# A change to a kernel

A Trainium2 kernel in raw Bass. Each change is traced through the code before it is run; then its result is given, and at the end why.

## The inputs

From the reference program:

~~~python
kernel_name = 'mk_seq_postln_d1_jaxref_r8_0e5d3e'
~~~

The reference program's inputs, by name, type and shape:

~~~text
L0_attn_x: float32 [4, 512, 128]
L0_attn_wq: float32 [128, 128]
L0_attn_wk: float32 [128, 128]
L0_attn_wv: float32 [128, 128]
L0_attn_wgq: float32 [128, 64]
L0_attn_wgk: float32 [128, 64]
L0_attn_wgv: float32 [128, 64]
L0_attn_r_out_w: float32 [64, 128]
L0_attn_gate_local_w: float32 [16, 8]
L0_attn_gate_remote_w: float32 [16, 8]
L0_attn_w_out: float32 [128, 128]
L0_ffn_W1: float32 [8, 128, 512]
L0_ffn_b1: float32 [8, 512]
L0_ffn_W2: float32 [8, 512, 128]
L0_ffn_b2: float32 [8, 128]
~~~

## The kernel

This version passes the check below. Parts that the changes do not touch are left out, as marked.

~~~python
from contextlib import ExitStack
import concourse.bass as bass
from concourse import mybir
ALU = mybir.AluOpType
ACT = mybir.ActivationFunctionType
AX = mybir.AxisListType
F32 = mybir.dt.float32
BF16 = mybir.dt.bfloat16
I32 = mybir.dt.int32
U32 = mybir.dt.uint32
P = 128
NEG = -1.0e30
ROUND = 12582912.0
def bass_windowed_latent_attention_hash_moe(
    nc, x, wq, wk, wv, wgq, wgk, wgv, r_out_w, gate_l, gate_r, w_out, W1, b1, W2, b2, out, seg,
):
    NB, S, D = x.shape
    H, HD = gate_l.shape
    LD = wgq.shape[1]
    LH = LD // HD
    W = 32
    NL = 64
    CH = S // NL
    E, _, F = W1.shape
    FC = F // P
    KT_ = S // P
    T = NB * KT_
    BLK = P // W
    HP = H // 2
    LP = LH // 2
    PW = 2 * HD + 2
    SCALE = float(HD) ** -0.5
    EPS = 1e-5
    SEG = seg.shape[0] // E
    BA = FC // 2
    RING = 4
    XW = D + 1
    with ExitStack() as ctx:
        def sb(name, shape, dt=F32):
            return ctx.enter_context(nc.sbuf_tensor(name, shape, dt))
        def bank(name, dt=F32):
            return ctx.enter_context(nc.psum_tensor(name, [P, 512], dt))
        def sem(name):
            return ctx.enter_context(nc.semaphore(name))
        x_tok = sb("x_tok", [P, T, D])
        wq_s, wk_s, wv_s, wout_s = (sb(n, [P, P]) for n in ("wq_s", "wk_s", "wv_s", "wout_s"))
        wgq_s, wgk_s = (sb(n, [P, P]) for n in ("wgq_s", "wgk_s"))
        wgv_s = sb("wgv_s", [P, LD])
        rout_s = sb("rout_s", [P, P])
        gcol = sb("gcol", [P, 2])
        ident = sb("ident", [P, P])
        warm = sb("warm", [1, 1])
        half = sb("half", [P, 2])
        blk16 = sb("blk16", [P, H])
        slot4 = sb("slot4", [P, 4])
        group4 = sb("group4", [P, 4])
        gmat = sb("gmat", [P, 2 * H])
        sel_l = sb("sel_l", [P, P], BF16)
        neg_l = sb("neg_l", [P, 2, 2 * W], BF16)
        sel_r = sb("sel_r", [P, P], BF16)
        neg_r = sb("neg_r", [P, KT_, NL], BF16)
        xT = sb("xT", [P, 2, W + S])
        KT = sb("KT", [P, 2, S])
        QT = sb("QT", [P, 2, S])
        Kx = sb("Kx", [P, 2, 4, W + S])
        Qg = sb("Qg", [P, 2, 4, S])
        xp = sb("xp", [P, 2, NL])
        GQT = sb("GQT", [P, 2, S])
        GKs = sb("GKs", [P, 2, NL])
        GKx = sb("GKx", [P, 2, LH, NL])
        GVx = sb("GVx", [P, 2, LP, PW])
        gex = sb("gex", [P, 2, KT_, 2 * H])
        gat = sb("gat", [P, 2, KT_, 2 * H])
        Vx = sb("Vx", [P, 2, BLK, HP, PW])
        Pr = sb("Pr", [P, 2, 3, 512])
        PTs = sb("PTs", [P, 3, 4, P])
        mx = sb("mx", [P, 3, 8])
        rs = sb("rs", [P, 2, HP + LP, 2])
        grs = sb("grs", [P, 2, H])
        loc = sb("loc", [P, 2, D])
        rem = sb("rem", [P, 2, P])
        remT = sb("remT", [P, P])
        att0 = sb("att0", [P, D])
        att = sb("att", [P, D])
# ... lines 85 to 90 left out
        before = sb("before", [P, P], BF16)
# ... lines 92 to 106 left out
        Z = E
        tiles = sb("tiles", [1, 4, Z + E + 1])
# ... lines 109 to 127 left out
        idx = sb("idx", [P, 1], U32)
        bS = [bank(f"bS{j}") for j in range(3)]
        bT = [bank(f"bT{j}") for j in range(2)]
        bV = bank("bV")
        bJ = bank("bJ")
        bL = bank("bL")
        rT, rM, aT, wO = (bL[:, i * P:(i + 1) * P] for i in range(4))
        bA, bB, bX, bY, bC = bS[0], bS[1], bS[2], bV, bT[0]
        x_in = [sem(f"x_in{b}") for b in range(NB)]
        wk_in, wq_in, wgq_in, wg_in, wv_in, wo_in, g_in = (
            sem(n) for n in ("wk_in", "wq_in", "wgq_in", "wg_in", "wv_in", "wo_in", "g_in"))
        gmat_ok = sem("gmat_ok")
        ident_ok = sem("ident_ok")
        heads_ok = sem("heads_ok")
        masks_ok = sem("masks_ok")
        vconst_ok = sem("vconst_ok")
        pj_ready = sem("pj_ready")
        pj_free = sem("pj_free")
        kx_done = sem("kx_done")
        qg_done = sem("qg_done")
        gk_done = sem("gk_done")
        xp_done = sem("xp_done")
        gat_done = sem("gat_done")
        scores = sem("scores")
        shifted = sem("shifted")
        exped = sem("exped")
        turned = sem("turned")
        turned_out = sem("turned_out")
        pv_done = sem("pv_done")
        normed = sem("normed")
        remT_up = sem("remT_up")
        remT_out = sem("remT_out")
        rem_up = sem("rem_up")
        gated = sem("gated")
        attT_up = sem("attT_up")
        attT_out = sem("attT_out")
        proj_up = sem("proj_up")
        summed = sem("summed")
        stats = sem("stats")
        ln_done = sem("ln_done")
        rstd_ok = sem("rstd_ok")
        dve_step = sem("dve_step")
        pool_step = sem("pool_step")
# ... lines 171 to 199 left out
        idx_ok = sem("idx_ok")
        chunks = [range(b * KT_, (b + 1) * KT_) for b in range(NB - 1)] + [range(T - KT_, T - 2), range(T - 2, T)]
        def others(t):
            b, k = divmod(t, KT_)
            u = []
            if b + 1 < NB:
                u += {0: [("xT", b + 1), ("K", b + 1)], 1: [("Q", b + 1), ("GQ", b + 1)], 2: [("G", b + 1)], 3: []}[k]
            if k == 0 and 2 <= b <= NB:
                u.append(("R", b - 2))
            if t == T + 2:
                u.append(("R", NB - 1))
            if t == 2:
                u.append(("B", 0))
            return u
        first_uses = [(n, 0) for n in ("xT", "K", "Q")]
        early_uses = [(n, 0) for n in ("GQ", "G")]
        pj = {}
        for use in (first_uses + [("V", 0)] + early_uses + others(0)
                    + [u for t in range(1, T + 3) for u in [("V", t)] * (t < T) + others(t)] + [("R", NB)]):
            pj[use] = len(pj)
        early_bank = {("K", 0): bT[0], ("Q", 0): bT[1], ("GQ", 0): bV, ("G", 0): bL}
        block = ctx.enter_context(nc.Block())
        def load_table(eng, tab, entries, ready, most):
            eng.wait_ge(ready, 1)
            return [eng.value_load(tab[0:1, i:i + 1], min_val=0, max_val=most) for i in entries]
        def expand(eng, dst, src, mask, n):
            return eng.tensor_tensor(
                dst, src.unsqueeze(1).to_broadcast([src.shape[0], n, src.shape[1]]),
                mask.unsqueeze(2).to_broadcast([src.shape[0], n, src.shape[1]]), ALU.mult)
        def ahead(eng, *sems, by=1):
            for s in sems:
                eng.sem_inc(s, by)
        @block.sync
        def _(sp):
            xr = x.rearrange("b (k p) d -> b p k d", p=P)
            def load_x(b):
                sp.dma_start(x_tok[:, b * KT_:(b + 1) * KT_, :], xr[b]).then_inc(x_in[b], 16)
# ... lines 237 to 244 left out
            sp.dma_start(b1r[:], b1.rearrange("e (c p) -> (e c) p", p=P)).then_inc(b_in, 16)
            for b in range(2, NB):
                load_x(b)
            sp.wait_ge(pad_ok, 1)
            sp.dma_start(seg.rearrange("(e s) w -> s e w", e=E)[0:P, :, :],
                         padrows[:].unsqueeze(1).to_broadcast([P, E, XW])).then_inc(padded, 16)
            for b in range(NB):
                sp.wait_ge(x_in[b], 16)
            sp.dma_start(b2r[:].rearrange("p e d -> p (e d)"),
# ... lines 254 to 259 left out
            def load(row, k):
                sp.dma_start(xs[:], seg[bass.ds(row, P), :]).then_inc(tile_in, 16)
                sp.dma_start(xk[:, bass.ds((k % RING) * XW, XW)], seg[bass.ds(row, P), :]).then_inc(kept, 16)
# ... lines 263 to 272 left out
                                            skip_runtime_bounds_check_because="rows of no token precede a group's"), k)
            sp.wait_ge(xT_up, first[E] + 1)
            sp.dma_start(xs[:], seg[(E - 1) * SEG:(E - 1) * SEG + P, :]).then_inc(tile_in, 16)
        @block.gpsimd
        def _(pool):
            count = [0]
            def link(ins):
                count[0] += 1
                ins.then_inc(pool_step, 1)
                pool.wait_ge(pool_step, count[0])
            def keep(v, base, pattern, mult, fill=0.0):
                link(nc.gpsimd.affine_select(out=v, in_=v, compare_op=ALU.is_ge, fill=fill, base=base,
                                             pattern=pattern, channel_multiplier=mult))
            link(nc.gpsimd.memset(ident[:], 0.0))
            nc.gpsimd.affine_select(out=ident[:], in_=ident[:], compare_op=ALU.not_equal, fill=1.0, base=0,
                                    pattern=[[-1, P]], channel_multiplier=1).then_inc(ident_ok, 1)
            nc.gpsimd.memset(half[:, 0:1], -0.5)
            nc.gpsimd.memset(half[:, 1:2], EPS)
            nc.gpsimd.memset(group4[:], 1.0)
            link(nc.gpsimd.memset(blk16[:], 1.0))
            keep(blk16[:], 0, [[-HD, H]], 1)
            keep(blk16[:], HD - 1, [[HD, H]], -1)
            link(nc.gpsimd.tensor_tensor(slot4[:], blk16[:, 0:4], blk16[:, 4:8], ALU.add))
            link(nc.gpsimd.tensor_tensor(slot4[:], slot4[:], blk16[:, 8:12], ALU.add))
            link(nc.gpsimd.tensor_tensor(slot4[:], slot4[:], blk16[:, 12:16], ALU.add))
            keep(group4[:], 0, [[-W, 4]], 1)
            nc.gpsimd.affine_select(out=group4[:], in_=group4[:], compare_op=ALU.is_ge, fill=0.0, base=W - 1,
                                    pattern=[[W, 4]], channel_multiplier=-1).then_inc(heads_ok, 1)
            nc.gpsimd.memset(sel_l[:], 0.0)
            link(nc.gpsimd.memset(neg_l[:], 0.0))
            link(nc.gpsimd.memset(neg_l[W:2 * W, 1, 0:W], NEG))
            v = sel_l[0:W, :].rearrange("r (n q) -> r n q", q=W)
            link(nc.gpsimd.affine_select(out=v, in_=v, compare_op=ALU.not_equal, fill=1.0, base=0,
                                         pattern=[[0, BLK], [-1, W]], channel_multiplier=1))
            v = sel_l[W:2 * W, 0:W]
            link(nc.gpsimd.affine_select(out=v, in_=v, compare_op=ALU.not_equal, fill=1.0, base=0,
                                         pattern=[[-1, W]], channel_multiplier=1))
            keep(neg_l[0:W, :, :], -1, [[0, 2], [1, 2 * W]], -1, NEG)
            nc.gpsimd.affine_select(out=neg_l[0:W, :, :], in_=neg_l[0:W, :, :], compare_op=ALU.is_ge, fill=NEG, base=W,
                                    pattern=[[0, 2], [-1, 2 * W]], channel_multiplier=1).then_inc(masks_ok, 1)
            def latent_masks():
                nc.gpsimd.memset(neg_r[:], 0.0)
                link(nc.gpsimd.memset(sel_r[:], 0.0))
                link(nc.gpsimd.memset(sel_r[0:P // CH, :], 1.0))
                keep(sel_r[0:P // CH, :], 0, [[1, P]], -CH)
                keep(sel_r[0:P // CH, :], CH - 1, [[-1, P]], CH)
                nc.gpsimd.affine_select(
                    out=neg_r[0:P // CH, :, :], in_=neg_r[0:P // CH, :, :], compare_op=ALU.is_ge, fill=NEG, base=0,
                    pattern=[[P // CH, KT_], [-1, NL]], channel_multiplier=1).then_inc(masks_ok, 1)
            def routing_constants():
                nc.gpsimd.memset(ones[:], 1.0)
                link(nc.gpsimd.memset(before[:], 1.0))
                keep(before[:], -1, [[1, P]], -1)
                link(nc.gpsimd.memset(padrows[:], 0.0))
                nc.gpsimd.iota(padrows[:, D:XW].bitcast(I32), pattern=[[0, 1]], base=T * P,
                               channel_multiplier=0).then_inc(pad_ok, 1)
                link(nc.gpsimd.iota(eint[:, 0:E], pattern=[[SEG, E]], base=P, channel_multiplier=0))
                link(nc.gpsimd.iota(eint[:, E:], pattern=[[1, E]], base=-3 * E, channel_multiplier=0))
                link(nc.gpsimd.tensor_copy(efl[:], eint[:]))
                link(nc.gpsimd.tensor_copy(nextrow[:], efl[:, 0:E]))
                link(nc.gpsimd.iota(x1[:, :, D].bitcast(I32), pattern=[[P, T]], base=0, channel_multiplier=1))
            def gate_columns():
                pool.wait_ge(g_in, 32)
                for q in range(2):
                    nc.gpsimd.tensor_scalar(gmat[:, q * H:(q + 1) * H], blk16[:], gcol[:, q:q + 1], None,
                                            ALU.mult).then_inc(gmat_ok, 1)
            def expand_k(b):
                pool.wait_ge(pj_free, pj[("K", b)] + 1)
                expand(nc.gpsimd, Kx[:, b % 2, :, W:], KT[:, b % 2, :], slot4[:], 4).then_inc(kx_done, 1)
            def expand_q(b):
                pool.wait_ge(pj_free, pj[("Q", b)] + 1)
                expand(nc.gpsimd, Qg[:, b % 2, :, :], QT[:, b % 2, :], group4[:], 4).then_inc(qg_done, 1)
            def expand_gk(b):
                pool.wait_ge(pj_free, pj[("G", b)] + 1)
                expand(nc.gpsimd, GKx[:, b % 2, :, :], GKs[:, b % 2, :], blk16[:, 0:LH], LH).then_inc(gk_done, 1)
            def layernorm(t):
                q = t % 2
                pool.wait_ge(stats, t + 1)
                link(nc.gpsimd.tensor_scalar(rstd[:, q, :], mv[:, q, 1:2], EPS, None, ALU.add))
                ins = nc.gpsimd.tensor_tensor(rstd[:, q, :], rstd[:, q, :], half[:, 0:1], ALU.pow)
                if t == T - 1:
                    ins.then_inc(rstd_ok, 1)
                    return
                link(ins)
                nc.gpsimd.tensor_scalar(x1[:, t, 0:D], y[:, q, :], mv[:, q, 0:1], rstd[:, q, :],
                                        ALU.subtract, ALU.mult).then_inc(ln_done, 1)
            def scatter(c):
                pool.wait_ge(placed, c + 1)
                if c == 0:
                    pool.wait_ge(padded, 16)
                for t in chunks[c]:
                    pool.wait_ge(ln_done, t + 1)
                    nc.gpsimd.indirect_dma_start(seg, bass.IndirectOffsetOnAxis(ap=pos[:, t:t + 1], axis=0),
                                                 x1[:, t, :], None).then_inc(scattered, 16)
            pool.wait_ge(pj_free, pj[("Q", 0)] + 1)
            expand(nc.gpsimd, Qg[:, 0, :, 0:P], QT[:, 0, 0:P], group4[:], 4).then_inc(qg_done, 1)
            latent_masks()
            gate_columns()
            expand_gk(0)
            expand(nc.gpsimd, Qg[:, 0, :, P:], QT[:, 0, P:], group4[:], 4).then_inc(qg_done, 1)
            routing_constants()
            for t in range(T + 3):
                b, k = divmod(t, KT_)
                if t >= 3:
                    layernorm(t - 3)
                if b + 1 < NB and k < 3:
                    (expand_k, expand_q, expand_gk)[k](b + 1)
                if t == 1:
                    pool.wait_ge(b2_in, 16)
                    nc.gpsimd.tensor_tensor(b2s[:, 0:E - 1, :], b2r[:, 0:E - 1, :], b2r[:, 1:E, :],
                                            ALU.add).then_inc(b2_ok, 1)
                    nc.gpsimd.tensor_tensor(b2s[:, E - 1, :], b2r[:, E - 1, :], b2r[:, 0, :], ALU.add).then_inc(b2_ok, 1)
                if k == 0 and 2 <= b <= NB:
                    scatter(b - 2)
            scatter(NB - 1)
            scatter(NB)
            ahead(pool, idx_ok, rs1, rs2, by=RING)
            first = [0] + load_table(pool, tile_table, range(1, E + 1), table_ok, T + E)
            def store(rows):
                nc.gpsimd.indirect_dma_start(
                    out.rearrange("b s d -> (b s) d"), bass.IndirectOffsetOnAxis(ap=idx[:], axis=0), rows, None,
                    bounds_check=T * P - 1, oob_is_err=False).then_inc(out_in, 16)
            link(nc.gpsimd.tensor_copy(idx[:], padrows[:, D:XW].bitcast(U32)))
            store(padrows[:, 0:D])
            pool.wait_ge(out_in, 16)
            store(padrows[:, 0:D])
            for e in range(E):
                with pool.Fori(first[e], first[e + 1]) as k:
                    pool.wait_ge(bn2, k + 1)
                    nc.gpsimd.tensor_tensor(rstd2[:], mv2[:, 1:2], half[:, 1:2], ALU.add).then_inc(rs1, 1)
                    pool.wait_ge(rs1, k + 1 + RING)
                    nc.gpsimd.tensor_tensor(rstd2[:], rstd2[:], half[:, 0:1], ALU.pow).then_inc(rs2, 1)
                    pool.wait_ge(out_in, k * 16 + 32)
                    nc.gpsimd.tensor_copy(idx[:], xk[:, bass.ds((k % RING) * XW + D, 1)].bitcast(U32)).then_inc(idx_ok, 1)
                    pool.wait_ge(table_ok, 1)
                    pool.wait_ge(idx_ok, k + 1 + RING)
                    pool.wait_ge(yo_ok, k + 1 + RING)
                    store(yo[:])
            pool.wait_ge(table_ok, 1)
            pool.wait_ge(out_in, first[E] * 16 + 32)
        @block.scalar
        def _(act):
            act.dma_start(wk_s[:], wk).then_inc(wk_in, 16)
            act.dma_start(wq_s[:], wq).then_inc(wq_in, 16)
            def take(use):
                kind, n = use
                act.wait_ge(pj_ready, pj[use] + 1)
                q = n % 2
                src = early_bank.get(use, bJ)
                if kind == "xT":
                    i = nc.scalar.copy(xT[:, q, W:], src[:])
                elif kind == "K":
                    i = nc.scalar.copy(KT[:, q, :], src[:])
                elif kind == "Q":
                    i = nc.scalar.copy(QT[:, q, :], src[:])
                elif kind == "GQ":
                    i = nc.scalar.copy(GQT[:, q, :], src[:])
                elif kind == "B":
                    i = nc.scalar.copy(b1c[:], bJ[:, 0:E * FC])
                elif kind == "R":
                    if n >= 1:
                        act.wait_ge(placed, n)
                    m = (len(chunks[n]) + 1) * E
                    i = nc.scalar.copy(ranks[:].rearrange("p k e -> p (k e)")[:, 0:m], bJ[:, 0:m])
                elif kind == "V":
                    if n >= 2:
                        act.wait_ge(pv_done, 3 * (n - 1))
                    for c in range(2):
                        h = slice(64 * c, 64 * c + 64)
                        i = nc.scalar.copy(Vx[h, q, :, :, c * HD:(c + 1) * HD],
                                           bJ[h, 0:BLK * D // 2].rearrange("p (n a d) -> p n a d", n=BLK, d=HD))
                else:
                    nc.scalar.mul(GKs[:, q, :], src[:, 0:NL], 1.0 / CH)
                    for c in range(2):
# ... lines 447 to 450 left out
                    i = nc.scalar.activation(gex[:, q, :, :],
                                             src[:, P:P + KT_ * 2 * H].rearrange("p (k g) -> p k g", k=KT_),
                                             ACT.Exp, scale=-1.0)
                i.then_inc(pj_free, 1)
            def exp(t, j):
                act.wait_ge(shifted, 3 * t + j + 1)
                v = Pr[:, t % 2, j, :]
                nc.scalar.activation(v, v, ACT.Exp, scale=SCALE).then_inc(exped, 1)
            def turned_copy(t, j):
                u = 3 * t + j
                act.wait_ge(turned, u + 1)
                if t >= 1:
                    act.wait_ge(pv_done, u - 2)
                nc.scalar.copy(PTs[:, j, :, :], bT[u % 2][:].rearrange("p (c q) -> p c q", c=4)).then_inc(turned_out, 1)
# ... lines 465 to 469 left out
            for t in range(T + 3):
# ... lines 471 to 476 left out
                if t < T:
                    take(("V", t))
                    for use in early_uses if t == 0 else []:
                        take(use)
                    exp(t, 0)
# ... lines 482 to 490 left out
                if t < T:
                    exp(t, 2)
            take(("R", NB))
            ahead(act, relu_a)
            first = [0] + load_table(act, tile_table, range(1, E + 1), table_ok, T + E)
# ... lines 496 to 508 left out
        def _(dve):
            count = [0]
            def link(ins):
                count[0] += 1
                ins.then_inc(dve_step, 1)
                dve.wait_ge(dve_step, count[0])
# ... lines 515 to 520 left out
            for c in range(2):
                h = slice(64 * c, 64 * c + 64)
                nc.vector.memset(Vx[h, :, :, :, 2 * HD + c:2 * HD + c + 1], 1.0)
                last = nc.vector.memset(GVx[h, :, :, 2 * HD + c:2 * HD + c + 1], 1.0)
            last.then_inc(vconst_ok, 1)
            def pooled(b):
                dve.wait_ge(pj_free, pj[("xT", b)] + 1)
                nc.vector.tensor_reduce(xp[:, b % 2, :], xT[:, b % 2, W:].rearrange("p (n c) -> p n c", c=CH),
                                        AX.X, ALU.add).then_inc(xp_done, 1)
            def gates(b):
                dve.wait_ge(pj_free, pj[("G", b)] + 1)
                g = gat[:, b % 2, :, :]
                link(nc.vector.tensor_scalar(g, gex[:, b % 2, :, :], 1.0, None, ALU.add))
                link(nc.vector.reciprocal(g, g))
            def shift(t, j):
                u = 3 * t + j
                dve.wait_ge(scores, u + 1)
                s = bS[j][:].rearrange("p (h k) -> p h k", h=8)
                link(nc.vector.tensor_reduce(mx[:, j, :], s, AX.X, ALU.max))
                if t >= 2:
                    dve.wait_ge(turned, u - 5)
                nc.vector.tensor_tensor(Pr[:, t % 2, j, :].rearrange("p (h k) -> p h k", h=8), s,
                                        mx[:, j, :].unsqueeze(2).to_broadcast([P, 8, 2 * W]),
                                        ALU.subtract).then_inc(shifted, 1)
            def normalise(t):
                q, b, k = t % 2, t // KT_, t % KT_
# ... lines 547 to 559 left out
            def gate(t):
                q, b, k = t % 2, t // KT_, t % KT_
                dve.wait_ge(rem_up, t + 1)
                if t >= 1:
                    dve.wait_ge(attT_up, t)
                link(nc.vector.tensor_tensor(
                    att0[:].rearrange("p (h d) -> p h d", d=HD), rM.rearrange("p (h d) -> p h d", d=HD),
                    gat[:, b % 2, k, H:].unsqueeze(2).to_broadcast([P, H, HD]), ALU.mult))
                nc.vector.tensor_tensor(att[:], att0[:], loc[:, q, :], ALU.add).then_inc(gated, 1)
            def residual(t):
                q = t % 2
                dve.wait_ge(proj_up, t + 1)
                if t >= 2:
                    dve.wait_ge(ln_done, t - 1)
                ins = nc.vector.tensor_tensor(y[:, q, :], wO, x_tok[:, t, :], ALU.add)
                ins.then_inc(summed, 1)
                dve.wait_ge(summed, t + 1)
                link(nc.vector.bn_stats(st[:, q, :], y[:, q, :]))
                nc.vector.bn_aggr(mv[:, q, :], st[:, q, :]).then_inc(stats, 1)
            def mark_rounded(c):
                m = len(chunks[c])
                dve.wait_ge(ln_done, chunks[c].stop)
                v = x1[:, chunks[c].start:chunks[c].stop, :]
                link(nc.vector.tensor_tensor(tsum[:, 0:m], v[:, :, 0], v[:, :, 1], ALU.add))
                link(nc.vector.tensor_scalar(near[:, 0:m], tsum[:, 0:m], ROUND, -ROUND, ALU.add, ALU.add))
                link(nc.vector.tensor_tensor(off[:, 0:m], near[:, 0:m], tsum[:, 0:m], ALU.subtract))
            def mark_truncated(c):
                m = len(chunks[c])
                nc.vector.tensor_scalar(over[:, 0:m], off[:, 0:m], 0.0, None, ALU.is_gt)
                link(nc.vector.tensor_scalar(frac[:, 0:m], off[:, 0:m], 0.0, None, ALU.not_equal))
                link(nc.vector.tensor_tensor(near[:, 0:m], near[:, 0:m], over[:, 0:m], ALU.subtract))
                link(nc.vector.scalar_tensor_tensor(frac[:, 0:m], tsum[:, 0:m], 0.0, frac[:, 0:m], ALU.is_lt, ALU.mult))
                link(nc.vector.tensor_tensor(near[:, 0:m], near[:, 0:m], frac[:, 0:m], ALU.add))
            def mark_group(c):
                m = len(chunks[c])
                link(nc.vector.tensor_scalar(off[:, 0:m], near[:, 0:m], 1.0 / E, 3.0 - 0.5 + 0.5 / E, ALU.mult, ALU.add))
                link(nc.vector.tensor_scalar(off[:, 0:m], off[:, 0:m], ROUND, -ROUND, ALU.add, ALU.add))
                link(nc.vector.scalar_tensor_tensor(near[:, 0:m], off[:, 0:m], -float(E), near[:, 0:m],
                                                    ALU.mult, ALU.add))
                nc.vector.tensor_tensor(onehot[:, 0:m, :], near[:, 0:m].unsqueeze(2).to_broadcast([P, m, E]),
                                        efl[:, E:].unsqueeze(1).to_broadcast([P, m, E]),
                                        ALU.is_equal).then_inc(marked, 1)
            def mark(c):
                mark_rounded(c)
                mark_truncated(c)
                mark_group(c)
            def place(c):
                m = len(chunks[c])
                dve.wait_ge(marked, c + 1)
                dve.wait_ge(pj_free, pj[("R", c)] + 1)
                link(nc.vector.tensor_tensor(cand[:, 0:m, :], ranks[:, 0:m, :],
                                             nextrow[:].unsqueeze(1).to_broadcast([P, m, E]), ALU.add))
                link(nc.vector.tensor_tensor(cand[:, 0:m, :], cand[:, 0:m, :], onehot[:, 0:m, :], ALU.mult))
                link(nc.vector.tensor_reduce(posf[:, 0:m], cand[:, 0:m, :], AX.X, ALU.add))
                link(nc.vector.tensor_tensor(nextrow[:], nextrow[:], ranks[:, m, :], ALU.add))
                nc.vector.tensor_copy(pos[:, chunks[c].start:chunks[c].stop], posf[:, 0:m]).then_inc(placed, 1)
# ... lines 616 to 628 left out
            pooled(0)
            dve.wait_ge(pj_free, pj[("K", 0)] + 1)
            dve.wait_ge(heads_ok, 1)
            for o in (slice(0, P), slice(P, S)):
                expand(nc.vector, Kx[:, 0, :, W + o.start:W + o.stop], KT[:, 0, o], slot4[:], 4).then_inc(kx_done, 1)
            for t in range(T + 3):
                b, k = divmod(t, KT_)
                if 2 <= t < T + 2:
                    normalise(t - 2)
                if t < T:
# ... lines 639 to 643 left out
                    shift(t, 1)
                    if k == 3 and 1 <= b < NB:
                        mark_truncated(b - 1)
                    if k == 0:
                        gates(b)
                if k == 0 and 2 <= b <= NB:
                    mark_group(b - 2)
                if t >= 3:
# ... lines 652 to 656 left out
                if t == T + 1:
                    mark(NB - 1)
                if k == 0 and 2 <= b <= NB:
                    place(b - 2)
            place(NB - 1)
            dve.wait_ge(rstd_ok, 1)
            q = (T - 1) % 2
            nc.vector.tensor_scalar(x1[:, T - 1, 0:D], y[:, q, :], mv[:, q, 0:1], rstd[:, q, :],
                                    ALU.subtract, ALU.mult).then_inc(ln_done, 1)
            mark(NB)
            place(NB)
            count_tiles()
            dve.wait_ge(b2_ok, 2)
# ... lines 670 to 674 left out
            def column_copy(k):
                dve.wait_ge(xT_up, k + 2)
                dve.wait_ge(up_b, k + 1)
                nc.vector.tensor_copy(xsT[:], bX[:, 0:P]).then_inc(xT_out, 1)
            def finish(k):
                dve.wait_ge(rs2, k + RING)
                dve.wait_ge(out_in, k * 16 + 16)
                nc.vector.tensor_scalar(yo[:], y2[:], mv2[:, 0:1], rstd2[:, 0:1],
                                        ALU.subtract, ALU.mult).then_inc(yo_ok, 1)
            column_copy(0)
            for e in range(E):
                a = (e + 1) % E
                with dve.Fori(first[e], first[e + 1]) as k:
                    dve.wait_ge(up_b, k + 2)
                    dve.wait_ge(down, k + 1)
                    for c in range(BA, FC):
                        nc.vector.tensor_scalar(hb[:, c, :], bC[:, c * P:(c + 1) * P], b1c[:, a * FC + c:a * FC + c + 1],
                                                0.0, ALU.add, ALU.max).then_inc(relu_b, 1)
                    column_copy(k + 1)
                    finish(k)
                    dve.wait_ge(down, k + 2)
                    nc.vector.tensor_tensor(ysum[:], bY[:, 0:D], b2s[:, e, :], ALU.add).then_inc(biased, 1)
                    dve.wait_ge(biased, k + 2)
                    dve.wait_ge(kept, k * 16 + 16)
                    nc.vector.scalar_tensor_tensor(y2[:], ysum[:], 0.5, xk[:, bass.ds((k % RING) * XW, D)],
                                                   ALU.mult, ALU.add).then_inc(y_ok, 1)
                    dve.wait_ge(y_ok, k + 2)
                    nc.vector.bn_stats(st2[:], y2[:]).then_inc(bn1, 1)
# ... lines 703 to 707 left out
        def _(pe):
            mm = nc.tensor.matmul
            def half_heads(w, c):
                return w[:].rearrange("p (a c d) -> p a c d", c=2, d=HD)[:, :, c, :]
            def fill(use):
                kind, n = use
                if use in early_bank:
                    pe.wait_ge(pj_free, pj[("xT", 0)] + 1)
                elif use == ("V", 0):
                    pe.wait_ge(pj_free, pj[("xT", 0)] + 1)
                elif pj[use] >= 1:
                    pe.wait_ge(pj_free, pj[use])
                q = n % 2
                dst = early_bank.get(use, bJ)
                if kind == "xT":
                    pe.wait_ge(x_in[n], 16)
                    for i in range(KT_):
                        last = nc.tensor.transpose(bJ[:, i * P:(i + 1) * P], x_tok[:, n * KT_ + i, :], ident[:])
                elif kind == "K":
                    if n == 0:
                        pe.wait_ge(wk_in, 16)
                    last = mm(dst[:], wk_s[:], xT[:, q, W:], start=True, stop=True)
                elif kind == "Q":
                    if n == 0:
                        pe.wait_ge(wq_in, 16)
                    last = mm(dst[:], wq_s[:], xT[:, q, W:], start=True, stop=True)
                elif kind == "GQ":
                    if n == 0:
                        pe.wait_ge(wgq_in, 16)
                    last = mm(dst[:], wgq_s[:], xT[:, q, W:], start=True, stop=True)
                elif kind == "B":
                    pe.wait_ge(b_in, 16)
                    last = nc.tensor.transpose(bJ[:, 0:E * FC], b1r[:], ident[0:E * FC, 0:E * FC])
                elif kind == "R":
                    pe.wait_ge(marked, n + 1)
                    m = len(chunks[n])
                    oh = onehot[:].rearrange("p k e -> p (k e)")
                    mm(bJ[:, 0:m * E], before[:], oh[:, 0:m * E], start=True, stop=False, skip_group_check=True)
                    for i in range(1, m + 1):
                        last = mm(bJ[:, i * E:(m + 1) * E], ones[:], oh[:, 0:(m + 1 - i) * E], start=False,
                                  stop=(i == m), skip_group_check=True)
                elif kind == "G":
                    pe.wait_ge(xp_done, n + 1)
                    if n == 0:
                        pe.wait_ge(wg_in, 32)
                        pe.wait_ge(gmat_ok, 2)
                        pe.wait_ge(pj_free, pj[("Q", 0)] + 1)
                    mm(dst[:, 0:NL], wgk_s[:], xp[:, q, :], start=True, stop=True)
                    for r in range(BLK):
                        mm(dst[r * W:(r + 1) * W, NL:NL + LD // 2], xp[:, q, (r % 2) * W:(r % 2 + 1) * W],
                           half_heads(wgv_s, r // 2), start=True, stop=True)
                    for i in range(KT_):
                        last = mm(dst[:, P + i * 2 * H:P + (i + 1) * 2 * H], QT[:, q, i * P:(i + 1) * P], gmat[:],
                                  start=True, stop=True)
                else:
                    b, k = divmod(n, KT_)
                    for i in range(BLK):
                        o = k * P + i * W
                        for r in range(BLK):
                            w = o + (r % 2) * W
                            last = mm(bJ[r * W:(r + 1) * W, i * D // 2:(i + 1) * D // 2], xT[:, b % 2, w:w + W],
                                      half_heads(wv_s, r // 2), start=True, stop=True)
                last.then_inc(pj_ready, 1)
            def mask(t, j):
                if t == 0 and j != 1:
                    pe.wait_ge(masks_ok, 1 + j // 2)
                if t >= 1:
                    pe.wait_ge(shifted, 3 * t + j - 2)
                k = t % KT_
                if j < 2:
                    sel, neg = sel_l, neg_l[:, 1 if k == 0 else 0, :]
                else:
                    sel, neg = sel_r, neg_r[:, k, :]
                mm(bS[j][:], sel[:], neg.unsqueeze(1).to_broadcast([P, 8, 2 * W]),
                   start=True, stop=False, skip_group_check=True)
            def score_local(t, j):
                b, k = divmod(t, KT_)
                q = b % 2
                if t <= 1 and j == 0:
                    pe.wait_ge(kx_done, t + 1)
                    pe.wait_ge(qg_done, t + 1)
                elif k == 0 and j == 0:
                    pe.wait_ge(kx_done, b + 2)
                    pe.wait_ge(qg_done, b + 2)
                for g in range(2):
                    for i in range(BLK):
                        o = k * P + i * W
                        last = mm(bS[j][i * W:(i + 1) * W, g * 256:(g + 1) * 256],
                                  Qg[:, q, 2 * j + g, o:o + W], Kx[:, q, :, o:o + 2 * W],
                                  start=False, stop=(g == 1), skip_group_check=True)
                last.then_inc(scores, 1)
            def score_latent(t):
                b, k = divmod(t, KT_)
                if k == 0:
                    pe.wait_ge(gk_done, b + 1)
                mm(bS[2][:], GQT[:, b % 2, k * P:(k + 1) * P], GKx[:, b % 2, :, :].rearrange("p h n -> p (h n)"),
                   start=False, stop=True, skip_group_check=True).then_inc(scores, 1)
            def turn(t, j):
                u = 3 * t + j
                pe.wait_ge(exped, u + 1)
                if u >= 2:
                    pe.wait_ge(turned_out, u - 1)
                for c in range(4):
                    last = nc.tensor.transpose(bT[u % 2][:, c * P:(c + 1) * P], Pr[:, t % 2, j, c * P:(c + 1) * P], ident[:])
                last.then_inc(turned, 1)
            def weigh(t, j):
                u, q = 3 * t + j, t % 2
                pe.wait_ge(turned_out, u + 1)
                if j == 0:
                    pe.wait_ge(pj_free, pj[("V", t)] + 1)
                    if t >= 1:
                        pe.wait_ge(normed, t)
                for c in range(4):
                    a = 4 * j + c
                    if j < 2:
                        for i in range(BLK):
                            last = mm(bV[i * W:(i + 1) * W, a * PW:(a + 1) * PW], PTs[:, j, c, i * W:(i + 1) * W],
                                      Vx[:, q, i, a, :], start=True, stop=True)
                    else:
                        last = mm(bV[:, a * PW:(a + 1) * PW], PTs[:, j, c, :], GVx[:, (t // KT_) % 2, c, :],
                                  start=True, stop=True)
                last.then_inc(pv_done, 1)
            pe.wait_ge(ident_ok, 1)
            pe.wait_ge(vconst_ok, 1)
            for use in first_uses:
                fill(use)
            for t in range(T + 3):
                for j in range(2):
                    if t < T:
                        mask(t, j)
                    if 1 <= t <= T:
                        turn(t - 1, j)
                if t >= 3:
                    pe.wait_ge(gated, t - 2)
                    nc.tensor.transpose(aT, att[:], ident[:]).then_inc(attT_up, 1)
                if t < T:
                    if t == 0:
                        pe.wait_ge(wv_in, 16)
                    fill(("V", t))
                    score_local(t, 0)
                    score_local(t, 1)
                    for use in early_uses if t == 0 else []:
                        fill(use)
                if 1 <= t <= T:
                    weigh(t - 1, 0)
                    weigh(t - 1, 1)
                if t >= 3:
                    pe.wait_ge(attT_out, t - 2)
                    mm(wO, attT[:], wout_s[:], start=True, stop=True).then_inc(proj_up, 1)
                if 1 <= t <= T:
                    turn(t - 1, 2)
                if t < T:
                    mask(t, 2)
                    score_latent(t)
                if 2 <= t < T + 2:
                    pe.wait_ge(normed, t - 1)
                    if t >= 3:
                        pe.wait_ge(summed, t - 2)
                    nc.tensor.transpose(rT, rem[:, t % 2, :], ident[:]).then_inc(remT_up, 1)
                for use in others(t)[0:1]:
                    fill(use)
                if 1 <= t <= T:
                    weigh(t - 1, 2)
                if 2 <= t < T + 2:
                    if t == 2:
                        pe.wait_ge(wo_in, 32)
                    pe.wait_ge(remT_out, t - 1)
                    mm(rM, remT[:], rout_s[:], start=True, stop=True).then_inc(rem_up, 1)
                for use in others(t)[1:]:
                    fill(use)
            fill(("R", NB))
            pe.wait_ge(f_in, 32)
            ahead(pe, xT_up, up_b, down)
            first = [0] + load_table(pe, tile_table, range(1, E + 1), table_ok, T + E)
            def columns(k):
                pe.wait_ge(tile_in, (k + 1) * 16)
                pe.wait_ge(xT_out, k + 1)
                nc.tensor.transpose(bX[:, 0:P], xs[:, 0:D], ident[:]).then_inc(xT_up, 1)
            columns(0)
            for e in range(E):
                a = (e + 1) % E
                with pe.Fori(first[e], first[e + 1]) as k:
                    pe.wait_ge(xT_out, k + 2)
                    pe.wait_ge(relu_a, k * (FC + BA) + 1)
                    for c in range(FC):
                        last = mm(bA[:, c * P:(c + 1) * P], w1_s[:, e, c * P:(c + 1) * P], xsT[:], start=True, stop=True)
                    last.then_inc(up_a, 1)
                    pe.wait_ge(relu_b, k * (FC - BA) + 1)
                    for c in range(FC):
                        last = mm((bB if c < BA else bC)[:, c * P:(c + 1) * P], w1_s[:, a, c * P:(c + 1) * P], xsT[:], start=True, stop=True)
                    last.then_inc(up_b, 1)
                    pe.wait_ge(biased, k + 1)
                    for c in range(FC):
                        pe.wait_ge(relu_a, k * (FC + BA) + c + 2)
                        mm(bY[:, 0:D], ha[:, c, :], w2_s[:, e, c, :], start=(c == 0), stop=False)
                    columns(k + 1)
                    for c in range(FC):
                        if c < BA:
                            pe.wait_ge(relu_a, k * (FC + BA) + FC + c + 2)
                        else:
                            pe.wait_ge(relu_b, k * (FC - BA) + c - BA + 2)
                        last = mm(bY[:, 0:D], hb[:, c, :], w2_s[:, a, c, :], start=False, stop=(c == FC - 1))
                    last.then_inc(down, 1)
_INS = ["L0_attn_x", "L0_attn_wq", "L0_attn_wk", "L0_attn_wv", "L0_attn_wgq", "L0_attn_wgk", "L0_attn_wgv",
        "L0_attn_r_out_w", "L0_attn_gate_local_w", "L0_attn_gate_remote_w", "L0_attn_w_out",
        "L0_ffn_W1", "L0_ffn_b1", "L0_ffn_W2", "L0_ffn_b2"]
def kernel(**inputs):
# ... lines 915 to 917 left out
    from concourse.bass_utils import run_bass_kernel_spmd as _run
    nc = _bacc.Bacc("TRN2", target_bir_lowering=False, num_devices=1)
    arrays, args = {}, []
    for name in _INS:
        a = _np.ascontiguousarray(inputs[name])
        arrays[f"in_{name}"] = a
        args.append(nc.dram_tensor(f"in_{name}", a.shape, _mybir.dt.from_np(a.dtype), kind="ExternalInput").ap())
    shape = inputs["L0_attn_x"].shape
    args.append(nc.dram_tensor("out0", shape, F32, kind="ExternalOutput").ap())
    n = shape[0] * shape[1]
    experts = inputs["L0_ffn_W1"].shape[0]
    args.append(nc.dram_tensor("groups", (experts * (n + P), P + 1), F32, kind="Internal").ap())
# ... lines 930 to 933 left out
~~~

## The check

Each version is built for the chip and then run in the instruction-level simulator with its race detector on. The run must end, and the outputs must be finite and agree with the reference within bounds. A version can fail by a data race, a semaphore race, a deadlock, NaN or inf, wrong values, a read of memory that it has not written, or a refusal by the build. The simulator fills memory that was never written with NaN and refuses most reads of bytes that still belong to an earlier tile.

## Change 1, to the kernel above

~~~diff
--- before.py
+++ after.py
@@ -53,7 +53,6 @@
         half = sb("half", [P, 2])
         blk16 = sb("blk16", [P, H])
         slot4 = sb("slot4", [P, 4])
-        group4 = sb("group4", [P, 4])
         gmat = sb("gmat", [P, 2 * H])
         sel_l = sb("sel_l", [P, P], BF16)
         neg_l = sb("neg_l", [P, 2, 2 * W], BF16)
@@ -63,7 +62,6 @@
         KT = sb("KT", [P, 2, S])
         QT = sb("QT", [P, 2, S])
         Kx = sb("Kx", [P, 2, 4, W + S])
-        Qg = sb("Qg", [P, 2, 4, S])
         xp = sb("xp", [P, 2, NL])
         GQT = sb("GQT", [P, 2, S])
         GKs = sb("GKs", [P, 2, NL])
@@ -144,7 +142,6 @@
         pj_ready = sem("pj_ready")
         pj_free = sem("pj_free")
         kx_done = sem("kx_done")
-        qg_done = sem("qg_done")
         gk_done = sem("gk_done")
         xp_done = sem("xp_done")
         gat_done = sem("gat_done")
@@ -288,16 +285,12 @@
                                     pattern=[[-1, P]], channel_multiplier=1).then_inc(ident_ok, 1)
             nc.gpsimd.memset(half[:, 0:1], -0.5)
             nc.gpsimd.memset(half[:, 1:2], EPS)
-            nc.gpsimd.memset(group4[:], 1.0)
             link(nc.gpsimd.memset(blk16[:], 1.0))
             keep(blk16[:], 0, [[-HD, H]], 1)
             keep(blk16[:], HD - 1, [[HD, H]], -1)
             link(nc.gpsimd.tensor_tensor(slot4[:], blk16[:, 0:4], blk16[:, 4:8], ALU.add))
             link(nc.gpsimd.tensor_tensor(slot4[:], slot4[:], blk16[:, 8:12], ALU.add))
-            link(nc.gpsimd.tensor_tensor(slot4[:], slot4[:], blk16[:, 12:16], ALU.add))
-            keep(group4[:], 0, [[-W, 4]], 1)
-            nc.gpsimd.affine_select(out=group4[:], in_=group4[:], compare_op=ALU.is_ge, fill=0.0, base=W - 1,
-                                    pattern=[[W, 4]], channel_multiplier=-1).then_inc(heads_ok, 1)
+            nc.gpsimd.tensor_tensor(slot4[:], slot4[:], blk16[:, 12:16], ALU.add).then_inc(heads_ok, 1)
             nc.gpsimd.memset(sel_l[:], 0.0)
             link(nc.gpsimd.memset(neg_l[:], 0.0))
             link(nc.gpsimd.memset(neg_l[W:2 * W, 1, 0:W], NEG))
@@ -339,9 +332,6 @@
             def expand_k(b):
                 pool.wait_ge(pj_free, pj[("K", b)] + 1)
                 expand(nc.gpsimd, Kx[:, b % 2, :, W:], KT[:, b % 2, :], slot4[:], 4).then_inc(kx_done, 1)
-            def expand_q(b):
-                pool.wait_ge(pj_free, pj[("Q", b)] + 1)
-                expand(nc.gpsimd, Qg[:, b % 2, :, :], QT[:, b % 2, :], group4[:], 4).then_inc(qg_done, 1)
             def expand_gk(b):
                 pool.wait_ge(pj_free, pj[("G", b)] + 1)
                 expand(nc.gpsimd, GKx[:, b % 2, :, :], GKs[:, b % 2, :], blk16[:, 0:LH], LH).then_inc(gk_done, 1)
@@ -364,19 +354,18 @@
                     pool.wait_ge(ln_done, t + 1)
                     nc.gpsimd.indirect_dma_start(seg, bass.IndirectOffsetOnAxis(ap=pos[:, t:t + 1], axis=0),
                                                  x1[:, t, :], None).then_inc(scattered, 16)
-            pool.wait_ge(pj_free, pj[("Q", 0)] + 1)
-            expand(nc.gpsimd, Qg[:, 0, :, 0:P], QT[:, 0, 0:P], group4[:], 4).then_inc(qg_done, 1)
             latent_masks()
             gate_columns()
             expand_gk(0)
-            expand(nc.gpsimd, Qg[:, 0, :, P:], QT[:, 0, P:], group4[:], 4).then_inc(qg_done, 1)
             routing_constants()
             for t in range(T + 3):
                 b, k = divmod(t, KT_)
                 if t >= 3:
                     layernorm(t - 3)
-                if b + 1 < NB and k < 3:
-                    (expand_k, expand_q, expand_gk)[k](b + 1)
+                if b + 1 < NB and k == 0:
+                    expand_k(b + 1)
+                if b + 1 < NB and k == 2:
+                    expand_gk(b + 1)
                 if t == 1:
                     pool.wait_ge(b2_in, 16)
                     nc.gpsimd.tensor_tensor(b2s[:, 0:E - 1, :], b2r[:, 0:E - 1, :], b2r[:, 1:E, :],
@@ -768,34 +757,37 @@
                             last = mm(bJ[r * W:(r + 1) * W, i * D // 2:(i + 1) * D // 2], xT[:, b % 2, w:w + W],
                                       half_heads(wv_s, r // 2), start=True, stop=True)
                 last.then_inc(pj_ready, 1)
+            def free_scores(t, j):
+                if t >= 1:
+                    pe.wait_ge(shifted, 3 * t + j - 2)
             def mask(t, j):
                 if t == 0 and j != 1:
                     pe.wait_ge(masks_ok, 1 + j // 2)
-                if t >= 1:
-                    pe.wait_ge(shifted, 3 * t + j - 2)
                 k = t % KT_
                 if j < 2:
                     sel, neg = sel_l, neg_l[:, 1 if k == 0 else 0, :]
                 else:
                     sel, neg = sel_r, neg_r[:, k, :]
                 mm(bS[j][:], sel[:], neg.unsqueeze(1).to_broadcast([P, 8, 2 * W]),
-                   start=True, stop=False, skip_group_check=True)
-            def score_local(t, j):
+                   start=(j == 2), stop=False, skip_group_check=True)
+            def score_rows(t, half):
                 b, k = divmod(t, KT_)
                 q = b % 2
-                if t <= 1 and j == 0:
+                if t <= 1 and half == 0:
                     pe.wait_ge(kx_done, t + 1)
-                    pe.wait_ge(qg_done, t + 1)
-                elif k == 0 and j == 0:
+                    pe.wait_ge(pj_free, pj[("Q", 0)] + 1)
+                elif k == 0 and half == 0:
                     pe.wait_ge(kx_done, b + 2)
-                    pe.wait_ge(qg_done, b + 2)
-                for g in range(2):
-                    for i in range(BLK):
-                        o = k * P + i * W
-                        last = mm(bS[j][i * W:(i + 1) * W, g * 256:(g + 1) * 256],
-                                  Qg[:, q, 2 * j + g, o:o + W], Kx[:, q, :, o:o + 2 * W],
-                                  start=False, stop=(g == 1), skip_group_check=True)
-                last.then_inc(scores, 1)
+                    pe.wait_ge(pj_free, pj[("Q", b)] + 1)
+                for i in range(BLK):
+                    o = k * P + i * W
+                    for j in range(2):
+                        g = 2 * j + half
+                        last = mm(bS[j][i * W:(i + 1) * W, half * 256:(half + 1) * 256],
+                                  QT[g * W:(g + 1) * W, q, o:o + W], Kx[g * W:(g + 1) * W, q, :, o:o + 2 * W],
+                                  start=(half == 0), stop=(half == 1), skip_group_check=True)
+                if half == 1:
+                    last.then_inc(scores, 2)
             def score_latent(t):
                 b, k = divmod(t, KT_)
                 if k == 0:
@@ -833,8 +825,6 @@
                 fill(use)
             for t in range(T + 3):
                 for j in range(2):
-                    if t < T:
-                        mask(t, j)
                     if 1 <= t <= T:
                         turn(t - 1, j)
                 if t >= 3:
@@ -844,8 +834,11 @@
                     if t == 0:
                         pe.wait_ge(wv_in, 16)
                     fill(("V", t))
-                    score_local(t, 0)
-                    score_local(t, 1)
+                    free_scores(t, 1)
+                    score_rows(t, 0)
+                    mask(t, 0)
+                    mask(t, 1)
+                    score_rows(t, 1)
                     for use in early_uses if t == 0 else []:
                         fill(use)
                 if 1 <= t <= T:
@@ -857,6 +850,7 @@
                 if 1 <= t <= T:
                     turn(t - 1, 2)
                 if t < T:
+                    free_scores(t, 2)
                     mask(t, 2)
                     score_latent(t)
                 if 2 <= t < T + 2:
~~~

### Trace

1. The hunks in the diff's order.
- SBUF buffers `group4` and `Qg` are deleted.
- Semaphore `qg_done` is deleted.
- On Pool, the `group4` fill and both of its selects go. The last `slot4` add drops its `link` and carries `heads_ok`.
- On Pool, `expand_q` goes, along with the two `Qg` expands before the loop and the k == 1 entry inside it. `expand_k` stays at k == 0 and `expand_gk` at k == 2.
- On PE, `free_scores` takes the `shifted` wait out of `mask`. `mask` now uses `start=(j == 2)`.
- On PE, `score_rows(t, half)` replaces `score_local`. It reads 32-partition slices of `QT` and `Kx`, writes `bS[0]` and `bS[1]`, and increments `scores` by 2 once.
- In the PE loop, the order is now: both turns, V fill, `free_scores(t, 1)`, half 0, the two masks, half 1. `free_scores(t, 2)` precedes `mask(t, 2)`.

2. Are the new products the same numbers? With H = 16 and HD = 8, W = 32 partitions hold four heads. `Qg[:, g]` was `QT` with every row outside 32g..32g+31 zeroed. A product over 128 rows with that operand equals a product over those 32 rows alone, and that is what `QT[g * W:(g + 1) * W, q, o:o + W]` against `Kx[g * W:(g + 1) * W, q, :, o:o + 2 * W]` computes. The moving operand is [32, 4, 64], 256 columns. The output is `half * 256` in `bS[j]` with g = 2j + half: half 0 gives g = 0 and 2, half 1 gives g = 1 and 3. The old code put `2 * j + g` at `g * 256`. The layout is identical.

3. Are the operands legal? Both inputs start at the same partition, one of 0, 32, 64, 96, and the output starts at 32i. The Trainium skill's TensorE page allows tile positions (32i, 32j) for K = M = 32, taken from these start partitions. The output is 256 fp32 columns, within one bank. `half` as a parameter shadows the SBUF tensor only inside `score_rows`, where that tensor is unused.

4. What do the written-bits do, now that the mask no longer starts the bank? Take t = 0, bank `bS[0]`, quadrant i.
- Half 0 has `start=(half == 0)`, so it clears the bits of the bank in quadrant i and writes columns 0..255, setting their bits.
- The same happens for each i = 0..3, so all four quadrants are cleared. The PSUM page gives the zero region as the bank times the written quadrants, so i = 1 does not disturb i = 0.
- `mask(t, 0)` without start adds on columns 0..255 and overwrites on 256..511, where the bits are clear. Stale scores of t-1 in 256..511 are thus replaced.
- Half 1 without start adds on 256..511.

The result is mask plus score in every column. `bS[1]` runs the same way with g = 2 and 3. `bS[2]` keeps start at `mask(t, 2)`, and `score_latent` adds.

5. Do different row tiles meet in one bank? The PSUM page warns that two TensorE writes from different row tiles into one bank and quadrant collide. In half 0, row tile 0 writes only `bS[0]` and row tile 2 only `bS[1]`. In half 1, row tile 1 writes `bS[0]` and row tile 3 `bS[1]`. Between the halves stand `mask(t, 0)` and `mask(t, 1)`, which use all 128 rows of `sel_l`, hence every row group, and so cannot run beside a 32-row tile. Before half 0 comes the V fill and after half 1 a fill or weigh, also over 128 rows. Consecutive i with one g are different column tiles of one row tile, which are allowed.

6. Can PE overwrite scores that DVE still reads? `free_scores(t, 1)` waits `shifted >= 3t - 1`. At t = 1 that is 2, met after `shift(0, 0)` and `shift(0, 1)`, both banks' last readers. At t = 2 it is 5, with the same meaning. `free_scores(t, 2)` waits 3t, which is `shift(t-1, 2)`. Halves and masks of `bS[0]` and `bS[1]` all follow the first wait on PE.

7. `scores`: one `then_inc(scores, 2)` sits on the last matmul of half 1, followed by 1 from `score_latent`. At t = 0 the values are 2, 3; at t = 1, 5, 6. `shift(t, 0)` waits 3t+1 and `shift(t, 1)` 3t+2; both pass at 3t+2, after all of half 1. `shift(t, 2)` waits 3t+3. The increment is on the last-issued matmul, and the TensorE page says matmuls complete in program order, concurrent tiles included. Is an increment of 2 allowed? The quick reference says compute semaphores go by 1, which reads as convention; `then_inc` takes a value. A small doubt about the build stays.

8. `QT` is now read by PE directly. ACT writes it in `take(("Q", b))` and raises `pj_free`. At t = 0 the wait is `pj_free >= pj[("Q", 0)] + 1` = 3, and at each later k == 0 it is `pj[("Q", b)] + 1`. The t = 1 case repeats the first. For reuse, Q(b+2) overwrites the slot at t = 4(b+1)+1 only after `pj_ready` from a PE matmul issued after all score matmuls of batch b. That covers write after read.

9. `Kx` at t = 0 reaches column 160 = W + 128, the first expand; at t = 1 column 288, the second. `kx_done >= t + 1` matches, and `b + 2` is unchanged for later batches. Columns 0..31 were read before the change too; their fill lies in left-out lines that the diff does not touch.

10. On Pool, the last `slot4` add is no longer waited on by Pool, while `expand_k(1)` on Pool reads `slot4`. Is that ordered? Later, `link(nc.gpsimd.memset(neg_l[:], 0.0))` waits for an instruction behind it on the same queue. A Q7 core starts the next instruction only after its share of the previous one, and the queue is FIFO, so completion of the memset on all cores covers the add. `expand_k` reads each partition on the core that wrote it besides. DVE's reader waits `heads_ok`, now on the add itself, whose inputs were linked. `blk16` is linked.

11. Among the waits that left with the deleted blocks: Pool's `pj_free` wait for Q. What follows on Pool is `latent_masks` and `gate_columns` (fresh buffers, `g_in`), then `expand_gk` with its own wait for G. No printed line still names `qg_done`, `Qg` or `group4`.

12. Could anything wait for ever? At `free_scores(t, 1)`, PE has already issued `turn(t-1, 1)` behind `exped >= 3t-1`, which implies `shifted >= 3t-1`; likewise `turn(t-1, 2)` and 3t. Between half 0 and half 1 the only wait is `masks_ok` at t = 0, raised by Pool before it needs PE. So the later `scores` increment needs nothing from `shift(t, 0)`. At t = 15, the last score (T = 16 if NB = 4), the same holds, and later trips skip both.

13. Weighing. No fault was found. The riskiest new access is the half 1 write of `bS[0]` from row tile 1 after row tile 0; it is closed by `mask(t, 0)` and `mask(t, 1)` over all rows between the halves, with `start=(half == 0)` making the sums come out right. What is left is the builder's view of `then_inc(scores, 2)` and row tiles at partition 96. The forecast is a pass.

Verdict before the run: it passes the check (chance of passing: 86 in 100).

### Result

The version failed with a data race.

~~~text
PsumBankConflict: PSUM bank conflict (core 0): PE WRITE(bS0) and the earlier PE WRITE(bS0) both use PSUM bank 0, partitions 0-31, and nothing orders them: the earlier instruction is PE instruction #23 and engine PE is only synchronized with PE instructions through #6. PSUM collision: two Tensor Engine matmuls from different row tiles (stationary operands at SBUF partitions 0 and 32, tiling mode 32x32) write the same PSUM bank quadrant (partitions 0-31 and 0-31) without ordering. The PE array runs different row tiles of one tiling mode concurrently; on trn2 this is NRT error 1004 (PSUM_COLLISION) at 4 or more fp32 columns per matmul and silently wrong sums at 1-2 columns.
Prior Instruction I-3081 :  PE Matmult wait:S[pj_free]>=3 out=[dt.float32@bS0_set:[[512, 32], [1, 256]]] in=[dt.float32@Kx_set:[[4352, 32], [544, 4], [1, 64]], dt.float32@QT_set:[[1024, 32], [1, 32]]] start_tensor_calc=True stop_tensor_calc=False tile_size=(32, 32) tile_position=(0, 0) 
Current Instruction I-3092 :  PE Matmult out=[dt.float32@bS0_set+256:[[512, 32], [1, 256]]] in=[dt.float32@Kx_set+139264:[[4352, 32], [544, 4], [1, 64]], dt.float32@QT_set+32768:[[1024, 32], [1, 32]]] start_tensor_calc=False stop_tensor_calc=True tile_size=(32, 32) tile_position=(32, 0) 
~~~

## Trying a fix

The message names two PE writes to `bS0`, partitions 0-31: the earlier, PE instruction #23, is at `tile_position=(0, 0)`, the current one at `(32, 0)`. They are half 0 and half 1 of `score_rows(0, half)` for i = 0, j = 0, with g = 0 and g = 1. PE is synchronized with itself only through #6. Slicing `QT` and `Kx` at `g * W` created these row tiles; step 5 took `mask(t, 0)` and `mask(t, 1)` as separators, but neither carries a completion that PE waits on. The same pair recurs in every quadrant, and in `bS[1]` with g = 2 and 3. A repair needs a completed-half-0 wait before half 1. Signalling on half 0's last matmul covers both banks; between tiles, `free_scores(t, 1)` already orders half 1 through DVE.

~~~diff
--- before.py
+++ after.py
@@ -143,4 +143,5 @@
         pj_free = sem("pj_free")
         kx_done = sem("kx_done")
+        half_up = sem("half_up")
         gk_done = sem("gk_done")
         xp_done = sem("xp_done")
@@ -780,4 +781,6 @@
                     pe.wait_ge(kx_done, b + 2)
                     pe.wait_ge(pj_free, pj[("Q", b)] + 1)
+                if half == 1:
+                    pe.wait_ge(half_up, t + 1)
                 for i in range(BLK):
                     o = k * P + i * W
@@ -789,4 +792,6 @@
                 if half == 1:
                     last.then_inc(scores, 2)
+                else:
+                    last.then_inc(half_up, 1)
             def score_latent(t):
                 b, k = divmod(t, KT_)
~~~

`half_up` rises once per `t`, on half 0's last-issued matmul, and matmuls complete in program order, so `half_up >= t + 1` covers all eight half 0 writes before half 1 reuses either bank. The increment is already issued ahead of the wait, so no cycle forms, and the new semaphore takes the place of `qg_done`. The remaining risk is a later fault hidden by this one, chiefly in the mixed mask and score accumulation or the counting of `scores`; both recount correctly. Chance of passing: 88 in 100.

The patched version passed the check.

The run confirms that with PE waiting on `half_up` before half 1 the race is gone and the values agree, though the patched version was not run on a chip. The patch cures the fault: half 1 now starts after half 0's writes have completed. Both masks still issue ahead of the wait, and the 32-row products stay. No printed line shows another place to mend.

## Why change 1 failed

The deciding rule is on the Trainium skill's PSUM page: different row tiles may not access one bank at the same time, and software must synchronize them. Disjoint columns do not help. Before the change the full-height operands `Qg` and `Kx` kept one row tile per bank.

That page reports error 1004 measured for such unsynchronized writes at 4 or more columns; these have 256. Whether the full-row masks in between would keep this pair apart on a chip was not run.

The trace in hindsight. Step 5 found the right place and the right warning, then closed it with "which use all 128 rows of `sel_l`, hence every row group, and so cannot run beside a 32-row tile". That made an intervening full-array matmul stand for a completion wait. The PSUM page leaves it to "software to ensure synchronization between them", and in the failing version no `wait_ge` between `score_rows(t, 0)` and `score_rows(t, 1)` is on anything that half 0 increments. At t = 0, `mask(t, 0)` waits on `masks_ok`, which Pool raises without half 0.

Step 13 repeated the false closure and left its doubt on `then_inc(scores, 2)`, which the patched version keeps and passes with.

To carry over. The increment may sit on that matmul or on a later one, since matmuls complete in program order; other PE matmuls in between are not that wait.
